# A change to a kernel

A Trainium2 kernel in raw Bass. Each change is traced through the code before it is run; then its result is given, and at the end why.

## The inputs

The reference program's inputs, by name, type and shape:

~~~text
L0_attn_hidden_states: float32 [8, 512, 128]
L0_attn_Wq: float32 [128, 128]
L0_attn_bq: float32 [128]
L0_attn_Wk: float32 [128, 128]
L0_attn_bk: float32 [128]
L0_attn_Wv: float32 [128, 128]
L0_attn_bv: float32 [128]
L0_attn_Wo: float32 [384, 128]
L0_attn_bo: float32 [128]
L0_attn_Wg: float32 [128, 3]
L0_attn_bg: float32 [3]
L0_attn_Wc: float32 [512, 128]
L0_attn_bc: float32 [128]
L0_attn_Ws: float32 [128, 1]
L0_attn_bs: float32 [1]
L0_ffn_Wq: float32 [1024, 128]
L0_ffn_keys: float32 [8, 32, 2, 64]
L0_ffn_W_down: float32 [8192, 128]
L0_ffn_W_up: float32 [8192, 128]
~~~

## The kernel

This version passes the check below. Parts that the changes do not touch are left out, as marked.

~~~python
from contextlib import ExitStack
import concourse.bass as bass
from concourse import mybir
from concourse.alu_op_type import AluOpType as ALU
F32 = mybir.dt.float32
ACT = mybir.ActivationFunctionType
AX_X = mybir.AxisListType.X
P = 128
RATIO = 4
SELECT_K = 64
WINDOW = 32
STEP_W = WINDOW // 2
N_HEADS = 16
COMP, SEL, WIN = range(3)
HEADS = 8
KEYS = 32
DKEY = 64
TOPK = 16
VECS = 2 * HEADS
ROW_LEN = [TOPK // (i + 1) for i in range(TOPK)]
CANDS = sum(ROW_LEN)
RUNS = []
# ... lines 23 to 33 left out
def program(nc, x, wq, bq, wk, bk, wv, bv, wo, bo, wg, bg, wc, bc, ws, bs,
            ffn_wq, ffn_keys, ffn_down, ffn_up, out):
    B, L, D = x.shape
    assert D == P and L % P == 0 and B % 2 == 0
    TB = L // P
    TILES = B * TB
# ... lines 40 to 44 left out
    SCALE = float((D // N_HEADS) ** -0.5)
    HK = HEADS * KEYS
    assert TB == 4 and BLOCKS == P and TB * WKEYS + CS <= 512 and 2 * HK <= 512
    ctx = ExitStack()
    with ctx:
        def sb(name, shape, dt=F32):
            return ctx.enter_context(nc.sbuf_tensor(name, shape, dt))
        def bank(name):
            return ctx.enter_context(nc.psum_tensor(name, [P, 512], F32))
        def sem(name):
            return ctx.enter_context(nc.semaphore(name))
        sim_bank = [bank(f"sim{i}") for i in range(2)]
        scratch = [bank(f"scratch{i}") for i in range(2)]
        s_bank = bank("s_bank")
# ... lines 59 to 64 stand in the diff
        neg_half = sb("neg_half", [P, TB])
        win_mask = sb("win_mask", [P, WKEYS])
        wq_sb, wk_sb, wv_sb = (sb(n, [P, D]) for n in ("wq_sb", "wk_sb", "wv_sb"))
        wc_sb = sb("wc_sb", [P, RATIO, D])
        wo_sb = sb("wo_sb", [P, 3, D])
        wz_sb = sb("wz_sb", [P, 4])
        bq_sb, bqs_sb, bk_sb, bv_sb, bc_sb = (sb(n, [P, 1]) for n in ("bq_sb", "bqs_sb", "bk_sb", "bv_sb", "bc_sb"))
        bz_sb = sb("bz_sb", [4, 1])
        bo_row = sb("bo_row", [1, D])
        fwq_sb = sb("fwq_sb", [P, HEADS, D])
        keys_sb = sb("keys_sb", [P, 2, P])
        keysT = sb("keysT", [P, HK])
        sim_w = sb("sim_w", [P, VECS * KEYS])
        down_sb = sb("down_sb", [CANDS, D])
        downT = sb("downT", [P, CANDS])
        up_sb = sb("up_sb", [CANDS, D])
# ... lines 81 to 95 stand in the diff
        gates = sb("gates", [P, TILES, 3])
        sc8 = sb("sc8", [B, L])
        sel_a = sb("sel_a", [B, L])
        sel_b = sb("sel_b", [B, L])
# ... lines 100 to 124 left out
        mv2 = sb("mv2", [P, TB, 2])
        var2 = sb("var2", [P, TB])
        rstd2 = sb("rstd2", [P, TB])
        prod2 = sb("prod2", [P, TB])
        nmr2 = sb("nmr2", [P, TB])
# ... lines 130 to 145 left out
        actT = sb("actT", [CANDS, L])
        tanh_f = sb("tanh_f", [P, TB, D])
        half_f = sb("half_f", [P, TB, D])
        y1 = sb("y1", [P, TB, D])
# ... lines 150 to 163 stand in the diff
        sim_ready, sim_top8, sim_used, top_done = sem("sim_ready"), sem("sim_top8"), sem("sim_used"), sem("top_done")
        shift_done, cand_ready = sem("shift_done"), sem("cand_ready")
        best8, best8_out, best_done, left_done = sem("best8"), sem("best8_out"), sem("best_done"), sem("left_done")
        exp_best, exp_done, den_done, rden_done = sem("exp_best"), sem("exp_done"), sem("den_done"), sem("rden_done")
        prob_done, wgt_done, c_ready, c_out = sem("prob_done"), sem("wgt_done"), sem("c_ready"), sem("c_out")
        act_done, f_ready, f_out = sem("act_done"), sem("f_ready"), sem("f_out")
        sel_step, rank_out, rankT_ready, rankT_out, pick_done = (
            sem(n) for n in ("sel_step", "rank_out", "rankT_ready", "rankT_out", "pick_done"))
        gate_exp, gate_step = sem("gate_exp"), sem("gate_step")
        s_ready, s_masked, max_done, p_exp, rinv_done, rgate_done, p_scaled = (
            sem(n) for n in ("s_ready", "s_masked", "max_done", "p_exp", "rinv_done", "rgate_done", "p_scaled"))
# ... lines 175 to 189 stand in the diff
        passed = {e: sem(f"passed_{i}") for i, e in enumerate(nc.engines)}
        def wait_reg(eng, signal, value):
# ... lines 192 to 224 stand in the diff
            sp.wait_ge(rank_out, 1)
            sp.dma_start(rank32[:, :], sel_rank[:, :].rearrange("b (t l) -> b t l", t=TB)).then_inc(y_stored, 16)
            load_tiles(1)
            with sp.Fori(2, B) as b:
                load_tiles(b)
                store_y(b - 2)
            store_y(B - 2)
            store_y(B - 1)
# ... lines 233 to 247 stand in the diff
                ins.then_inc(consts, 1)
                pool.wait_ge(consts, steps[0])
            step(nc.gpsimd.memset(ident[:, :], 0.0))
            step(nc.gpsimd.affine_select(out=ident[:, :], in_=ident[:, :], compare_op=ALU.not_equal, fill=1.0,
# ... lines 252 to 257 left out
            step(nc.gpsimd.memset(win_mask[:, :], TAKEN))
            for w in range(WPT):
# ... lines 260 to 276 stand in the diff
                if not (first and n < 1):
                    pool.wait_ge(cand_ready, n)
                nc.gpsimd.tensor_tensor(shifted[:, :, :], top[d][:, :, :],
                                        top[d][:, :, 0:1].to_broadcast([P, VECS, TOPK]),
                                        ALU.subtract).then_inc(shift_done, 1)
# ... lines 282 to 291 left out
            def weigh(n, j, first=False):
# ... lines 293 to 296 left out
                nc.gpsimd.tensor_tensor(prob[:, :, :], e_all[d][:, :, :], e_left[d][:, :, :],
                                        ALU.subtract).then_inc(prob_done, 1)
# ... lines 299 to 302 left out
                nc.gpsimd.tensor_tensor(wgt[d][:, :, :], prob[:, :, :],
                                        rden[d][:, :].unsqueeze(2).to_broadcast([P, HEADS, CANDS]),
                                        ALU.mult).then_inc(wgt_done, 1)
            def gelu_times_weights(b):
                pool.wait_ge(c_out, b + 1)
                nc.gpsimd.tensor_tensor(actT[:, :], geluT[:, bass.ts(b, L)], c_sb[:, :],
                                        ALU.mult).then_inc(act_done, 1)
            def scale_probs(b):
                pool.wait_ge(rinv_done, b + 1)
                nc.gpsimd.tensor_tensor(rgate[:, 0:TB], rinv[:, 0:TB], gates[:, bass.ts(b, TB), WIN], ALU.mult)
                nc.gpsimd.tensor_tensor(rgate[:, TB:TB + 2], rinv[:, TB:TB + 2],
                                        gates[:, bass.ds(b * TB, 1), COMP:SEL + 1].rearrange("p a g -> p (a g)"),
                                        ALU.mult).then_inc(rgate_done, 1)
                pool.wait_ge(rgate_done, b + 1)
                nc.gpsimd.tensor_tensor(p_win[:, :, :], p_win[:, :, :],
                                        rgate[:, 0:TB].unsqueeze(2).to_broadcast([P, TB, WKEYS]), ALU.mult)
                nc.gpsimd.tensor_tensor(p_cs[:, 0:BLOCKS], p_cs[:, 0:BLOCKS],
                                        rgate[:, TB:TB + 1].to_broadcast([P, BLOCKS]), ALU.mult)
                nc.gpsimd.tensor_tensor(p_cs[0:SELECT_K, BLOCKS:CS], p_cs[0:SELECT_K, BLOCKS:CS],
                                        rgate[0:SELECT_K, TB + 1:TB + 2].to_broadcast([SELECT_K, SELECT_K]),
# ... lines 323 to 335 stand in the diff
                pool.wait_ge(y_step, 3 * b + 1)
                nc.gpsimd.tensor_tensor(y2[:, :, :], y1[:, :, :], half_f[:, :, :], ALU.add).then_inc(y_step, 1)
                pool.wait_ge(y_step, 3 * b + 2)
                pool.wait_ge(s_done, b + 1)
                nc.gpsimd.tensor_tensor(y3[:, :, :], y2[:, :, :], s_norm[:, :, :], ALU.mult).then_inc(y_step, 1)
                pool.wait_ge(y_step, 3 * b + 3)
                pool.wait_ge(y_stored, 16 * (b + 1))
                nc.gpsimd.tensor_tensor(y_sb[:, :, :], y3[:, :, :], x_sb[:, bass.ts(b, TB), :],
                                        ALU.add).then_inc(y_done, 1)
# ... lines 345 to 351 stand in the diff
                    if j == 2 and not first:
                        gelu_times_weights(b - 1)
                    build_cands(n, j, first)
                    if j == 0 and not first:
# ... lines 356 to 361 stand in the diff
            weigh(TILES - 2, 0)
            norm2(B - 1)
            weigh(TILES - 1, 1)
            gelu_times_weights(B - 1)
# ... lines 366 to 405 stand in the diff
                if not (first and n < 2):
                    act.wait_ge(rden_done, n - 1)
                nc.scalar.activation(e_best[d][:, :, :], best[d][:, :, :], ACT.Exp).then_inc(exp_best, 1)
                if not (first and n < 2):
                    act.wait_ge(wgt_done, n - 1)
                nc.scalar.activation(e_all[d][:, :, :], cand[d][:, :, :], ACT.Exp)
                act.wait_ge(left_done, 2 * n + 2)
                nc.scalar.activation(e_left[d][:, :, :], left[d][:, :, :], ACT.Exp).then_inc(exp_done, 1)
            def unit(b, k, outs):
                act.wait_ge(unit_full, m_unit(b, k) + 1)
                for dst, cols, bias, scale in outs:
                    src = scratch[k % 2][0:dst.shape[0], cols:cols + dst.shape[1]]
# ... lines 418 to 421 left out
                last.then_inc(unit_out, 1)
            def norm_attention(b):
                act.wait_ge(norm2_ready, b + 1)
                for j in range(TB):
                    last = nc.scalar.activation(s_norm[:, j, :], out_bank[:, bass.ts(j, D)], ACT.Identity,
                                                bias=nmr2[:, j:j + 1], scale=rstd2[:, j:j + 1])
                last.then_inc(s_done, 1)
            def weights_out(b):
                act.wait_ge(c_ready, TB * b + TB)
                nc.scalar.activation(c_sb[:, :], c_bank[0:CANDS, :], ACT.Copy).then_inc(c_out, 1)
            def silu_parts(b):
                act.wait_ge(f_ready, b + 1)
                f_v = f_bank[:, :].rearrange("p (t d) -> p t d", t=TB)
                nc.scalar.activation(tanh_f[:, :, :], f_v, ACT.Tanh, scale=0.5)
                nc.scalar.activation(half_f[:, :, :], f_v, ACT.Copy, scale=0.5).then_inc(f_out, 1)
            def body(b, first=False):
                for j in range(TB):
                    n = TB * b + j
                    if not (first and n < 2):
                        exps(n - 2, j, first)
                    if j == 0:
                        act.wait_ge(unit_full, m_unit(b, U_QW) + 1)
                        overlap = bass.AP(scratch[U_QW % 2], 0, [[512, P], [STEP_W, L // WINDOW], [1, WINDOW]])
                        nc.scalar.activation(qw[:, :].rearrange("p (w t) -> p w t", t=WINDOW), overlap, ACT.Identity,
                                             bias=bqs_sb[:, 0:1], scale=SCALE).then_inc(unit_out, 1)
                        unit(b, U_KW, [(kw[:, :], 0, bk_sb, 1.0)])
                        unit(b, U_VW, [(vw[:, :], 0, bv_sb, 1.0)])
                        unit(b, U_COMP, [(csT[:, 0:BLOCKS], 0, bc_sb, 1.0)])
                    if j == 1:
# ... lines 451 to 454 left out
                        unit(b, U_QK, [(qcs[:, :], 0, bqs_sb, SCALE), (kcs[:, :], CS, bk_sb, 1.0)])
                        unit(b, U_V, [(vcs[:, :], 0, bv_sb, 1.0)])
                    if j == 2:
                        if not first:
# ... lines 459 to 464 stand in the diff
                                                 bias=nmax[:, g:g + 1], accum_out=rsum[:, g:g + 1])
                        nc.scalar.activation(p_cs[:, 0:BLOCKS], s_bank[:, TB * WKEYS:TB * WKEYS + BLOCKS], ACT.Exp,
                                             bias=nmax[:, TB:TB + 1], accum_out=rsum[:, TB:TB + 1])
                        nc.scalar.activation(p_cs[0:SELECT_K, BLOCKS:CS],
                                             s_bank[0:SELECT_K, TB * WKEYS + BLOCKS:TB * WKEYS + CS], ACT.Exp,
                                             bias=nmax[0:SELECT_K, TB + 1:TB + 2],
# ... lines 471 to 480 left out
            exps(TILES - 2, 0)
            norm_attention(B - 1)
            exps(TILES - 1, 1)
            weights_out(B - 1)
# ... lines 485 to 493 stand in the diff
                last.then_inc(counter, 1)
                wait_reg(dve, counter, before + 1)
                for j in range(TB):
                    last = nc.vector.bn_aggr(mv[:, j, :], st[:, j, :])
                last.then_inc(done, 1)
# ... lines 499 to 530 stand in the diff
                    dve.wait_ge(rden_done, n)
                dve.wait_ge(exp_best, n + 1)
                nc.vector.tensor_reduce(den[:, :], e_best[d][:, :, :], AX_X, ALU.add).then_inc(den_done, 1)
# ... lines 534 to 562 left out
            def take_best(n, j, first=False):
                d = j % 2
                halves = [range(h * HALF_H, (h + 1) * HALF_H) for h in range(2)]
                if not (first and n < 2):
                    dve.wait_ge(exp_best, n - 1)
                wait_reg(dve, cand_ready, n + 1)
                for hs in halves:
                    for h in hs:
                        last = nc.vector.max(best[d][:, h, 0:8], cand[d][:, h, :])
                    last.then_inc(best8, 1)
                if not (first and n < 1):
                    dve.wait_ge(left_done, 2 * n)
                for k, hs in enumerate(halves):
                    wait_reg(dve, best8, 2 * n + 1 + k)
                    for h in hs:
                        last = nc.vector.match_replace(out=crest[:, h, :], in_to_replace=best[d][:, h, 0:8],
                                                       in_values=cand[d][:, h, :], imm_value=TAKEN)
                    last.then_inc(best8_out, 1)
                for k, hs in enumerate(halves):
                    wait_reg(dve, best8_out, 2 * n + 1 + k)
                    for h in hs:
                        last = nc.vector.max(best[d][:, h, 8:16], crest[:, h, :])
                    last.then_inc(best_done, 1)
                if not (first and n < 2):
                    dve.wait_ge(exp_done, n - 1)
                for k, hs in enumerate(halves):
                    wait_reg(dve, best_done, 2 * n + 1 + k)
                    for h in hs:
                        last = nc.vector.match_replace(out=left[d][:, h, :], in_to_replace=best[d][:, h, 8:16],
                                                       in_values=crest[:, h, :], imm_value=TAKEN)
                    last.then_inc(left_done, 1)
# ... lines 594 to 596 left out
            def select_tokens():
                dve.wait_ge(sc8_in, 16)
                k = 0
                src, dst = sc8, sel_a
                for r in range(SELECT_K // 8):
                    k += 1
                    chain(k, nc.vector.max(sel_m[:, :], src[:, :]))
                    k += 1
                    chain(k, nc.vector.match_replace(out=dst[:, :], in_to_replace=sel_m[:, :],
                                                     in_values=src[:, :], imm_value=NO_SCORE))
                    src, dst = dst, (sel_b if dst is sel_a else sel_a)
                k += 1
                chain(k, nc.vector.tensor_scalar(sel_mask[:, :], src[:, :], NO_SCORE, None, ALU.is_equal))
                k += 1
                chain(k, nc.vector.tensor_tensor_scan(sel_cnt[:, :], sel_mask[:, :], zero_row[0:B, :], 0.0,
                                                      ALU.add, ALU.add))
                nc.vector.tensor_tensor(sel_rank[:, :], sel_cnt[:, :], sel_mask[:, :], ALU.mult).then_inc(rank_out, 1)
            def normalise_gates():
                dve.wait_ge(gate_exp, 1)
# ... lines 616 to 632 left out
            def maxima(b):
                dve.wait_ge(s_ready, b + 1)
                nc.vector.tensor_tensor(s_win[:, :, :], s_bank[:, 0:TB * WKEYS].rearrange("p (g k) -> p g k", g=TB),
                                        win_mask[:, :].unsqueeze(1).to_broadcast([P, TB, WKEYS]),
                                        ALU.add).then_inc(s_masked, 1)
                nc.vector.tensor_reduce(nmax[:, TB:TB + 1], s_bank[:, TB * WKEYS:TB * WKEYS + BLOCKS], AX_X, ALU.max,
                                        negate=True)
                nc.vector.tensor_reduce(nmax[0:SELECT_K, TB + 1:TB + 2],
                                        s_bank[0:SELECT_K, TB * WKEYS + BLOCKS:TB * WKEYS + CS], AX_X, ALU.max,
                                        negate=True)
                dve.wait_ge(s_masked, b + 1)
                nc.vector.tensor_reduce(nmax[:, 0:TB], s_win[:, :, :], AX_X, ALU.max, negate=True).then_inc(max_done, 1)
            def norm2_stats(b):
                dve.wait_ge(out_ready, b + 1)
                stats_of(lambda j: out_bank[:, bass.ts(j, D)], st2, mv2, stats2, b, mean2)
            def body(b, first=False):
                for j in range(TB):
# ... lines 650 to 673 stand in the diff
            with dve.Fori(1, B) as b:
                body(b)
            denominators(TILES - 2, 0, False)
            norm2_stats(B - 1)
            take_best(TILES - 1, 1)
            denominators(TILES - 1, 1, False)
        @block.tensor
# ... lines 681 to 719 stand in the diff
                    pe.wait_ge(sim_used, 2 * n - 2)
                mm(sim_bank[j % 2][:, :], xTc[:, j, :], sim_w[:, :], start=True, stop=True).then_inc(sim_ready, 1)
# ... lines 722 to 733 left out
            def project_windows(b):
                for k, w in ((U_QW, wq_sb), (U_KW, wk_sb), (U_VW, wv_sb)):
                    o = fill(m_unit(b, k), k % 2)
                    mm(o[:, 0:WTOK], w[:, :], xT_all[:, bass.ds(b * L, WTOK)],
                       start=True, stop=True).then_inc(unit_full, 1)
                o = fill(m_unit(b, U_COMP), U_COMP % 2)
                rows = xT_all[:, bass.ts(b, L)].rearrange("p (c r) -> p r c", r=RATIO)
                for r in range(RATIO):
                    last = mm(o[:, 0:BLOCKS], wc_sb[:, r, :], rows[:, r, :], start=(r == 0), stop=(r == RATIO - 1))
                last.then_inc(unit_full, 1)
            def project_selected(b):
# ... lines 745 to 750 left out
                last.then_inc(unit_full, 1)
                o = fill(m_unit(b, U_SELT), U_SELT % 2, m_unit(b, U_SEL))
                nc.tensor.transpose(o[:, 0:SELECT_K], xsel[:, :], ident[0:SELECT_K, 0:SELECT_K]).then_inc(unit_full, 1)
                o = fill(m_unit(b, U_QK), U_QK % 2, m_unit(b, U_SELT))
                mm(o[:, 0:CS], wq_sb[:, :], csT[:, :], start=True, stop=True)
                mm(o[:, CS:2 * CS], wk_sb[:, :], csT[:, :], start=True, stop=True).then_inc(unit_full, 1)
                o = fill(m_unit(b, U_V), U_V % 2)
# ... lines 758 to 764 stand in the diff
                    mm(s_bank[:, bass.ts(g, WKEYS)], qw[:, bass.ts(g, P)], kw[:, k0:k0 + WKEYS], start=True, stop=True)
                c0 = TB * WKEYS
                mm(s_bank[:, c0:c0 + BLOCKS], qcs[:, 0:BLOCKS], kcs[:, 0:BLOCKS], start=True, stop=True)
                mm(s_bank[0:SELECT_K, c0 + BLOCKS:c0 + CS], qcs[:, BLOCKS:CS], kcs[:, BLOCKS:CS],
                   start=True, stop=True).then_inc(s_ready, 1)
            def values_out(b):
# ... lines 771 to 774 left out
                last.then_inc(unit_full, 1)
                o = fill(m_unit(b, U_VWC), U_VWC % 2)
                mm(o[:, 0:D], vcs[:, 0:BLOCKS], wo_sb[:, COMP, :], start=True, stop=True)
                mm(o[0:SELECT_K, D:2 * D], vcs[:, BLOCKS:CS], wo_sb[:, SEL, :], start=True, stop=True).then_inc(unit_full, 1)
            def attention_out(b, first=False):
# ... lines 780 to 783 left out
                last.then_inc(unit_full, 1)
                o = fill(m_unit(b, U_PTC), U_PTC % 2)
                nc.tensor.transpose(o[:, 0:P], p_cs[:, 0:BLOCKS], ident[:, :])
                nc.tensor.transpose(o[0:SELECT_K, P:P + SELECT_K], p_cs[0:SELECT_K, BLOCKS:CS],
                                    ident[0:SELECT_K, 0:SELECT_K]).then_inc(unit_full, 1)
                pe.wait_ge(unit_out, m_unit(b, U_PTC) + 1)
                if not first:
                    pe.wait_ge(s_done, b)
                for j in range(TB):
# ... lines 793 to 795 left out
                    mm(o, ones_row[:, :], bo_row[:, :], start=False, stop=False)
                    if j == 0:
                        mm(o, pT_cs[:, 0, :], vwc[:, 0, :], start=False, stop=False)
# ... lines 799 to 808 stand in the diff
                        if first:
                            pe.wait_ge(y_stored, 16)
                            nc.tensor.transpose(f_bank[:, 0:TILES], rank32[:, :],
                                                ident[0:TILES, 0:TILES]).then_inc(rankT_ready, 1)
                        project_selected(b)
                        attention_scores(b, first)
                    if j == 2:
                        values_out(b)
                        if not first:
                            experts_out(b - 1)
# ... lines 819 to 838 stand in the diff
_INS = ["L0_attn_hidden_states", "L0_attn_Wq", "L0_attn_bq", "L0_attn_Wk", "L0_attn_bk", "L0_attn_Wv",
        "L0_attn_bv", "L0_attn_Wo", "L0_attn_bo", "L0_attn_Wg", "L0_attn_bg", "L0_attn_Wc", "L0_attn_bc",
# ... lines 841 to 856 left out
~~~

## The check

Each version is built for the chip and then run in the instruction-level simulator with its race detector on. The run must end, and the outputs must be finite and agree with the reference within bounds. A version can fail by a data race, a semaphore race, a deadlock, NaN or inf, wrong values, a read of memory that it has not written, or a refusal by the build. The simulator fills memory that was never written with NaN and refuses most reads of bytes that still belong to an earlier tile.

## Change 1, to the kernel above

~~~diff
--- before.py
+++ after.py
@@ -59,6 +59,7 @@
         out_bank = bank("out_bank")
         c_bank = bank("c_bank")
         f_bank = bank("f_bank")
+        h_bank = [c_bank, out_bank]
         ident = sb("ident", [P, P])
         ones_row = sb("ones_row", [1, P])
         rank_row = sb("rank_row", [P, SELECT_K])
@@ -81,15 +82,15 @@
         x_sb = sb("x_sb", [P, TILES, D])
         xn_all = sb("xn_all", [P, TILES, D])
         xT_all = sb("xT_all", [P, TILES * P])
-        xns = [sb(f"xns{i}", [P, TB, D]) for i in range(2)]
         xTc = sb("xTc", [P, TB, P])
-        st1 = sb("st1", [P, TB, 6])
+        st1 = [sb(f"st1_{i}", [P, TB, 6]) for i in range(2)]
         mv1 = [sb(f"mv1_{i}", [P, TB, 2]) for i in range(2)]
+        var1 = [sb(f"var1_{i}", [P, TB]) for i in range(2)]
         rstd1 = [sb(f"rstd1_{i}", [P, TB]) for i in range(2)]
+        prod1 = [sb(f"prod1_{i}", [P, TB]) for i in range(2)]
+        nmr1 = [sb(f"nmr1_{i}", [P, TB]) for i in range(2)]
         geluT = sb("geluT", [CANDS, TILES * P])
-        zs = [sb(f"zs{i}", [4, L]) for i in range(2)]
-        zrow = sb("zrow", [1, TILES * P])
-        zg = sb("zg", [P, TILES, 4])
+        zT_all = sb("zT_all", [4, TILES * P])
         gexp = sb("gexp", [P, TILES, 3])
         gsig = sb("gsig", [P, TILES, 3])
         gsum = sb("gsum", [P, TILES])
@@ -150,14 +151,16 @@
         y2 = sb("y2", [P, TB, D])
         y3 = sb("y3", [P, TB, D])
         y_sb = sb("y_sb", [P, TB, D])
-        x_first, x_rest = sem("x_first"), sem("x_rest")
+        x_in = [sem(f"x_in{i}") for i in range(3)]
         w_ffn, w_att, w_late = sem("w_ffn"), sem("w_att"), sem("w_late")
+        W_FFN, W_ATT, W_LATE = 3 + len(RUNS), 4, 10 + len(RUNS)
+        bqs_done = sem("bqs_done")
         consts = sem("consts")
         prep_pe, prep_dve = sem("prep_pe"), sem("prep_dve")
-        stats1, mean1, rstd1_done, xn_done = sem("stats1"), sem("mean1"), sem("rstd1_done"), sem("xn_done")
+        stats1, mean1, norm1_ready, xn_done = sem("stats1"), sem("mean1"), sem("norm1_ready"), sem("xn_done")
         pool_step = sem("pool_step")
-        xn_stored = [sem(f"xn_stored{i}") for i in range(2)]
-        z_stored = [sem(f"z_stored{i}") for i in range(2)]
+        xt_full, xt_out, h_full, gelu_done, z_full, z_out, zg_full, zg_out = (
+            sem(n) for n in ("xt_full", "xt_out", "h_full", "gelu_done", "z_full", "z_out", "zg_full", "zg_out"))
         sc8_in = sem("sc8_in")
         unit_full, unit_out = sem("unit_full"), sem("unit_out")
         tile_in = [sem(f"tile_in{j}") for j in range(TB)]
@@ -175,15 +178,11 @@
         out_ready, stats2, mean2, norm2_ready, s_done = (
             sem(n) for n in ("out_ready", "stats2", "mean2", "norm2_ready", "s_done"))
         y_step, y_done, y_stored = sem("y_step"), sem("y_done"), sem("y_stored")
-        A_UNITS = 4
-        A_XT, A_GELU, A_Z, A_ZG = range(A_UNITS)
         M_UNITS = 12
         (U_QW, U_KW, U_VW, U_COMP, U_SEL, U_SELT, U_QK, U_V,
          U_VWW, U_VWC, U_PTW, U_PTC) = range(M_UNITS)
-        def a_unit(b, k):
-            return A_UNITS * b + k
         def m_unit(b, k):
-            return A_UNITS * B + M_UNITS * b + k
+            return M_UNITS * b + k
         x_v = x.rearrange("b (t p) d -> p (b t) d", p=P)
         out_v = out.rearrange("b (t p) d -> p (b t) d", p=P)
         CONSTS = 4 + WPT
@@ -192,33 +191,32 @@
             eng.wait_ge(signal, value)
             if not isinstance(value, int):
                 eng.sem_inc(passed[eng.engine], 1)
+        def load_experts(eng, dst, src, signal):
+            for i0, rows, length, at in RUNS:
+                part = src[i0 * TOPK:(i0 + rows) * TOPK, :].rearrange("(i j) d -> i j d", j=TOPK)[:, 0:length, :]
+                eng.dma_start(dst[at:at + rows * length, :], part).then_inc(signal, 16)
         block = ctx.enter_context(nc.Block())
         @block.sync
         def _(sp):
-            sp.dma_start(x_sb[:, 0:2 * TB, :], x_v[:, 0:2 * TB, :]).then_inc(x_first, 16)
-            sp.dma_start(x_sb[:, 2 * TB:, :], x_v[:, 2 * TB:, :]).then_inc(x_rest, 16)
+            for i, (t0, t1) in enumerate(((0, TB), (TB, 2 * TB), (2 * TB, TILES))):
+                sp.dma_start(x_sb[:, t0:t1, :], x_v[:, t0:t1, :]).then_inc(x_in[i], 16)
+            for dst, src in ((wq_sb, wq), (wk_sb, wk), (wv_sb, wv)):
+                sp.dma_start(dst[:, :], src[:, :]).then_inc(w_late, 16)
+            for dst, src in ((bq_sb, bq), (bk_sb, bk), (bv_sb, bv), (bc_sb, bc)):
+                sp.dma_start(dst[:, :], src.rearrange("(n a) -> n a", a=1)).then_inc(w_late, 16)
+            sp.dma_start(wc_sb[:, :, :], wc.rearrange("(r p) n -> p r n", p=P)).then_inc(w_late, 16)
             sp.dma_start(wo_sb[:, :, :], wo.rearrange("(r p) n -> p r n", p=P)).then_inc(w_late, 16)
-            sp.dma_start(wc_sb[:, :, :], wc.rearrange("(r p) n -> p r n", p=P)).then_inc(w_late, 16)
             sp.dma_start(bo_row[:, :], bo.rearrange("(a n) -> a n", a=1)).then_inc(w_late, 16)
-            def store_pair(p):
-                for s in range(2):
-                    b = 2 * p + s
-                    sp.wait_ge(xn_done, b + 1)
-                    sp.dma_start(xn_all[:, bass.ts(b, TB), :], xns[s][:, :, :]).then_inc(xn_stored[s], 16)
-                    sp.wait_ge(unit_out, a_unit(b, A_Z) + 1)
-                    sp.dma_start(zrow[:, bass.ts(b, L)], zs[s][0:1, :]).then_inc(z_stored[s], 16)
+            load_experts(sp, up_sb, ffn_up, w_late)
             def load_tiles(b, reload=True):
                 for j in range(TB):
                     if reload:
                         sp.wait_ge(sim_ready, TB * (b - 1) + j + 1)
                     sp.dma_start(xTc[:, j, :], xT_all[:, bass.ds((TB * b + j) * P, P)]).then_inc(tile_in[j], 16)
-            store_pair(0)
+            sp.wait_ge(xt_out, 1)
             load_tiles(0, reload=False)
-            with sp.Fori(1, B // 2) as p:
-                store_pair(p)
-            for s in range(2):
-                sp.wait_ge(z_stored[s], 16 * (B // 2))
-            sp.dma_start(sc8[:, :], zrow[0:1, :].rearrange("a (b l) -> a b l", b=B)).then_inc(sc8_in, 16)
+            sp.wait_ge(z_out, B)
+            sp.dma_start(sc8[:, :], zT_all[0:1, :].rearrange("a (b l) -> a b l", b=B)).then_inc(sc8_in, 16)
             def store_y(b):
                 sp.wait_ge(y_done, b + 1)
                 sp.dma_start(out_v[:, bass.ts(b, TB), :], y_sb[:, :, :]).then_inc(y_stored, 16)
@@ -233,15 +231,6 @@
             sp.wait_ge(y_stored, 16 * (B + 1))
         @block.gpsimd
         def _(pool):
-            for half in range(2):
-                pool.dma_start(fwq_sb[half * DKEY:(half + 1) * DKEY, :, :],
-                               ffn_wq[bass.ts(half, HEADS * DKEY), :].rearrange("(h c) d -> c h d", h=HEADS)
-                               ).then_inc(w_ffn, 16)
-            pool.dma_start(keys_sb[:, :, :], ffn_keys.rearrange("(t h) k s c -> (h k) t (s c)", t=2)).then_inc(w_ffn, 16)
-            for dst, src in ((down_sb, ffn_down), (up_sb, ffn_up)):
-                for i0, rows, length, at in RUNS:
-                    part = src[i0 * TOPK:(i0 + rows) * TOPK, :].rearrange("(i j) d -> i j d", j=TOPK)[:, 0:length, :]
-                    pool.dma_start(dst[at:at + rows * length, :], part).then_inc(w_ffn, 16)
             steps = [0]
             def step(ins):
                 steps[0] += 1
@@ -260,17 +249,24 @@
                 step(nc.gpsimd.memset(win_mask[w * WINDOW:(w + 1) * WINDOW, w * STEP_W:w * STEP_W + WINDOW], 0.0))
             step(nc.gpsimd.iota(rank_row[:, :], pattern=[[1, SELECT_K]], base=1, channel_multiplier=0,
                                 allow_small_or_imprecise_dtypes=True))
-            def rstd_pair(p):
+            def norm_terms(mv, eps, var, rstd, prod, nmr, before, done):
+                nc.gpsimd.tensor_scalar(var[:, :], mv[:, :, 1], eps, None, ALU.add).then_inc(pool_step, 1)
+                pool.wait_ge(pool_step, before + 1)
+                nc.gpsimd.tensor_tensor(rstd[:, :], var[:, :], neg_half[:, :], ALU.pow).then_inc(pool_step, 1)
+                pool.wait_ge(pool_step, before + 2)
+                nc.gpsimd.tensor_tensor(prod[:, :], mv[:, :, 0], rstd[:, :], ALU.mult).then_inc(pool_step, 1)
+                wait_reg(pool, pool_step, before + 3)
+                nc.gpsimd.tensor_scalar(nmr[:, :], prod[:, :], -1.0, None, ALU.mult).then_inc(done, 1)
+            def norm1_pair(p, first=False):
                 for s in range(2):
                     b = 2 * p + s
+                    if not first:
+                        pool.wait_ge(xn_done, b - 1)
                     wait_reg(pool, mean1, b + 1)
-                    nc.gpsimd.tensor_scalar(rstd1[s][:, :], mv1[s][:, :, 1], 1e-5, None, ALU.add).then_inc(pool_step, 1)
-                    pool.wait_ge(pool_step, b + 1)
-                    nc.gpsimd.tensor_tensor(rstd1[s][:, :], rstd1[s][:, :], neg_half[:, :],
-                                            ALU.pow).then_inc(rstd1_done, 1)
-            rstd_pair(0)
+                    norm_terms(mv1[s], 1e-5, var1[s], rstd1[s], prod1[s], nmr1[s], 3 * b, norm1_ready)
+            norm1_pair(0, first=True)
             with pool.Fori(1, B // 2) as p:
-                rstd_pair(p)
+                norm1_pair(p)
             def build_cands(n, j, first):
                 d = j % 2
                 pool.wait_ge(top_done, 2 * n + 2)
@@ -323,13 +319,7 @@
                                         ALU.mult).then_inc(p_scaled, 1)
             def norm2(b):
                 wait_reg(pool, mean2, b + 1)
-                nc.gpsimd.tensor_scalar(var2[:, :], mv2[:, :, 1], 4e-6, None, ALU.add).then_inc(pool_step, 1)
-                pool.wait_ge(pool_step, B + 3 * b + 1)
-                nc.gpsimd.tensor_tensor(rstd2[:, :], var2[:, :], neg_half[:, :], ALU.pow).then_inc(pool_step, 1)
-                pool.wait_ge(pool_step, B + 3 * b + 2)
-                nc.gpsimd.tensor_tensor(prod2[:, :], mv2[:, :, 0], rstd2[:, :], ALU.mult).then_inc(pool_step, 1)
-                wait_reg(pool, pool_step, B + 3 * b + 3)
-                nc.gpsimd.tensor_scalar(nmr2[:, :], prod2[:, :], -1.0, None, ALU.mult).then_inc(norm2_ready, 1)
+                norm_terms(mv2, 4e-6, var2, rstd2, prod2, nmr2, 3 * B + 3 * b, norm2_ready)
             def finish_rows(b):
                 pool.wait_ge(f_out, b + 1)
                 nc.gpsimd.tensor_tensor(y1[:, :, :], half_f[:, :, :], tanh_f[:, :, :], ALU.mult).then_inc(y_step, 1)
@@ -345,7 +335,7 @@
             def body(b, first=False):
                 for j in range(TB):
                     n = TB * b + j
-                    if j == TB - 1:
+                    if j == TB - 1 and not first:
                         scale_probs(b)
                     if not (first and n < 2):
                         weigh(n - 2, j, first)
@@ -356,6 +346,8 @@
                         norm2(b - 1)
                     if j == TB - 1 and not first:
                         finish_rows(b - 1)
+                    if j == TB - 1 and first:
+                        scale_probs(b)
             body(0, first=True)
             with pool.Fori(1, B) as b:
                 body(b)
@@ -366,40 +358,48 @@
             finish_rows(B - 1)
         @block.scalar
         def _(act):
-            for dst, src in ((wq_sb, wq), (wk_sb, wk), (wv_sb, wv)):
-                act.dma_start(dst[:, :], src[:, :]).then_inc(w_att, 16)
+            act.dma_start(keys_sb[:, :, :], ffn_keys.rearrange("(t h) k s c -> (h k) t (s c)", t=2)).then_inc(w_ffn, 16)
+            for half in range(2):
+                act.dma_start(fwq_sb[half * DKEY:(half + 1) * DKEY, :, :],
+                              ffn_wq[bass.ts(half, HEADS * DKEY), :].rearrange("(h c) d -> c h d", h=HEADS)
+                              ).then_inc(w_ffn, 16)
+            load_experts(act, down_sb, ffn_down, w_ffn)
             act.dma_start(wz_sb[:, 0:1], ws[:, :]).then_inc(w_att, 16)
             act.dma_start(wz_sb[:, 1:4], wg[:, :]).then_inc(w_att, 16)
-            for dst, src in ((bq_sb, bq), (bk_sb, bk), (bv_sb, bv), (bc_sb, bc)):
-                act.dma_start(dst[:, :], src.rearrange("(n a) -> n a", a=1)).then_inc(w_att, 16)
             act.dma_start(bz_sb[0:1, :], bs.rearrange("(n a) -> n a", a=1)).then_inc(w_att, 16)
             act.dma_start(bz_sb[1:4, :], bg.rearrange("(n a) -> n a", a=1)).then_inc(w_att, 16)
-            act.wait_ge(w_att, 16 * 11)
-            nc.scalar.activation(bqs_sb[:, :], bq_sb[:, :], ACT.Copy, scale=SCALE)
-            def prologue_pair(p, first=False):
-                for s in range(2):
-                    b = 2 * p + s
-                    act.wait_ge(unit_full, a_unit(b, A_XT) + 1)
-                    nc.scalar.activation(xT_all[:, bass.ts(b, L)], scratch[A_XT % 2][:, :],
-                                         ACT.Copy).then_inc(unit_out, 1)
-                    act.wait_ge(unit_full, a_unit(b, A_GELU) + 1)
-                    nc.scalar.activation(geluT[:, bass.ts(b, L)], scratch[A_GELU % 2][0:CANDS, :],
-                                         ACT.Gelu).then_inc(unit_out, 1)
-                    act.wait_ge(unit_full, a_unit(b, A_Z) + 1)
-                    if not first:
-                        act.wait_ge(z_stored[s], 16 * p)
-                        act.wait_ge(unit_full, a_unit(b - 2, A_ZG) + 1)
-                    nc.scalar.activation(zs[s][:, :], scratch[A_Z % 2][0:4, :], ACT.Identity,
-                                         bias=bz_sb[:, 0:1]).then_inc(unit_out, 1)
-                    act.wait_ge(unit_full, a_unit(b, A_ZG) + 1)
-                    nc.scalar.activation(zg[:, bass.ts(b, TB), :],
-                                         scratch[A_ZG % 2][:, 0:4 * TB].rearrange("p (t g) -> p t g", t=TB),
-                                         ACT.Copy).then_inc(unit_out, 1)
-            prologue_pair(0, first=True)
-            with act.Fori(1, B // 2) as p:
-                prologue_pair(p)
-            act.wait_ge(unit_out, A_UNITS * B)
-            nc.scalar.activation(gexp[:, :, :], zg[:, :, 1:4], ACT.Exp, scale=-1.0).then_inc(gate_exp, 1)
+            act.wait_ge(w_att, 16 * W_ATT)
+            def norm_rows(b, s):
+                act.wait_ge(norm1_ready, b + 1)
+                for j in range(TB):
+                    t = bass.ds(TB * b + j, 1)
+                    last = nc.scalar.activation(xn_all[:, t, :].rearrange("p a d -> p (a d)"),
+                                                x_sb[:, t, :].rearrange("p a d -> p (a d)"), ACT.Identity,
+                                                bias=nmr1[s][:, j:j + 1], scale=rstd1[s][:, j:j + 1])
+                last.then_inc(xn_done, 1)
+            def take_out(b, s):
+                act.wait_ge(xt_full, b + 1)
+                nc.scalar.activation(xT_all[:, bass.ts(b, L)], scratch[s][:, :], ACT.Copy).then_inc(xt_out, 1)
+                act.wait_ge(h_full, b + 1)
+                nc.scalar.activation(geluT[:, bass.ts(b, L)], h_bank[s][0:CANDS, :], ACT.Gelu).then_inc(gelu_done, 1)
+                act.wait_ge(z_full, b + 1)
+                nc.scalar.activation(zT_all[:, bass.ts(b, L)], f_bank[0:4, :], ACT.Identity,
+                                     bias=bz_sb[:, 0:1]).then_inc(z_out, 1)
+            norm_rows(0, 0)
+            norm_rows(1, 1)
+            with act.Fori(0, B // 2 - 1) as p:
+                take_out(2 * p, 0)
+                norm_rows(2 * p + 2, 0)
+                take_out(2 * p + 1, 1)
+                norm_rows(2 * p + 3, 1)
+            take_out(B - 2, 0)
+            take_out(B - 1, 1)
+            act.wait_ge(w_late, 16 * W_LATE)
+            nc.scalar.activation(bqs_sb[:, :], bq_sb[:, :], ACT.Copy, scale=SCALE).then_inc(bqs_done, 1)
+            act.wait_ge(bqs_done, 1)
+            act.wait_ge(zg_full, 1)
+            nc.scalar.activation(gexp[:, :, :], s_bank[:, 0:4 * TILES].rearrange("p (t g) -> p t g", g=4)[:, :, 1:4],
+                                 ACT.Exp, scale=-1.0).then_inc(gate_exp, 1)
             def exps(n, j, first=False):
                 d = j % 2
                 act.wait_ge(best_done, 2 * n + 2)
@@ -459,6 +459,7 @@
                             weights_out(b - 1)
                         unit(b, U_VWW, [(vww[:, :, :].rearrange("p t d -> p (t d)"), 0, None, 1.0)])
                         unit(b, U_VWC, [(vwc[:, :, :].rearrange("p t d -> p (t d)"), 0, None, 1.0)])
+                    if j == (3 if first else 2):
                         act.wait_ge(max_done, b + 1)
                         for g in range(TB):
                             nc.scalar.activation(p_win[:, g, :], s_win[:, g, :], ACT.Exp,
@@ -485,9 +486,6 @@
             silu_parts(B - 1)
         @block.vector
         def _(dve):
-            dve.wait_ge(prep_pe, 1)
-            nc.vector.tensor_copy(keysT[:, :], f_bank[:, 0:HK])
-            nc.vector.tensor_copy(downT[:, :], c_bank[:, 0:CANDS]).then_inc(prep_dve, 1)
             def stats_of(src, st, mv, counter, before, done):
                 for j in range(TB):
                     last = nc.vector.bn_stats(st[:, j, :], src(j))
@@ -499,32 +497,22 @@
             def prologue_pair(p, first=False):
                 for s in range(2):
                     b = 2 * p + s
-                    if not first:
-                        dve.wait_ge(xn_done, 2 * p)
-                        wait_reg(dve, mean1, b)
-                    elif s == 1:
-                        dve.wait_ge(mean1, 1)
+                    if first:
+                        dve.wait_ge(x_in[s], 16)
+                    else:
+                        dve.wait_ge(norm1_ready, b - 1)
                     stats_of(lambda j: x_sb[:, bass.ds(TB * b + j, 1), :].rearrange("p a d -> p (a d)"),
-                             st1, mv1[s], stats1, b, mean1)
-                for s in range(2):
-                    b = 2 * p + s
-                    dve.wait_ge(rstd1_done, b + 1)
-                    if not first:
-                        dve.wait_ge(unit_full, a_unit(b - 2, A_XT) + 1)
-                        dve.wait_ge(xn_stored[s], 16 * p)
-                    for j in range(TB):
-                        last = nc.vector.tensor_scalar(
-                            xns[s][:, j, :], x_sb[:, bass.ds(TB * b + j, 1), :].rearrange("p a d -> p (a d)"),
-                            mv1[s][:, j, 0:1], rstd1[s][:, j:j + 1], ALU.subtract, ALU.mult)
-                    last.then_inc(xn_done, 1)
-            dve.wait_ge(x_first, 16)
+                             st1[s], mv1[s], stats1, b, mean1)
             prologue_pair(0, first=True)
-            dve.wait_ge(prep_pe, 2)
-            nc.vector.tensor_copy(sim_w[:, 0:HK], s_bank[:, 0:HK])
-            nc.vector.tensor_copy(sim_w[:, HK:2 * HK], out_bank[:, 0:HK]).then_inc(prep_dve, 1)
-            dve.wait_ge(x_rest, 16)
+            dve.wait_ge(prep_pe, 1)
+            nc.vector.tensor_copy(keysT[:, :], f_bank[:, 0:HK])
+            nc.vector.tensor_copy(downT[:, :], c_bank[:, 0:CANDS]).then_inc(prep_dve, 1)
+            dve.wait_ge(x_in[2], 16)
             with dve.Fori(1, B // 2) as p:
                 prologue_pair(p)
+            dve.wait_ge(prep_pe, 2)
+            nc.vector.tensor_copy(sim_w[:, 0:HK], sim_bank[0][:, 0:HK])
+            nc.vector.tensor_copy(sim_w[:, HK:2 * HK], sim_bank[1][:, 0:HK]).then_inc(prep_dve, 1)
             def denominators(n, j, first):
                 d = j % 2
                 if not (first and n < 1):
@@ -650,24 +638,24 @@
                     n = TB * b + j
                     tail = (lambda: denominators(n - 2, j, first)) if not (first and n < 2) else None
                     sort_scores(n, j, first, tail)
-                    if first and j == 0:
-                        dve.wait_ge(consts, CONSTS)
-                        select_tokens()
-                    if j == 0 and not first:
-                        norm2_stats(b - 1)
-                    if j == 2:
-                        maxima(b)
-                    if not (first and n < 1):
-                        take_best(n - 1, j - 1, first)
-                    if first and j == 1:
+                    if first and j == 2:
                         normalise_gates()
                         dve.wait_ge(rankT_ready, 1)
                         nc.vector.tensor_copy(rankT[:, :], f_bank[:, 0:TILES]).then_inc(rankT_out, 1)
                         dve.wait_ge(rankT_out, 1)
                         pick_matrix(0)
                     if j == 0 and not first:
+                        norm2_stats(b - 1)
+                    if j == (3 if first else 2):
+                        maxima(b)
+                    if not (first and n < 1):
+                        take_best(n - 1, j - 1, first)
+                    if first and j == 1:
+                        dve.wait_ge(consts, CONSTS)
+                        select_tokens()
+                    if j == 0 and not first:
                         pick_matrix(b)
-                    if j == 2:
+                    if j == (3 if first else 2):
                         dve.wait_ge(p_exp, b + 1)
                         nc.vector.reciprocal(rinv[:, :], rsum[:, :]).then_inc(rinv_done, 1)
             body(0, first=True)
@@ -681,39 +669,44 @@
         def _(pe):
             mm = nc.tensor.matmul
             pe.wait_ge(consts, CONSTS)
-            pe.wait_ge(w_ffn, 16 * (3 + 2 * len(RUNS)))
+            pe.wait_ge(w_ffn, 16 * W_FFN)
             for t in range(2):
                 nc.tensor.transpose(f_bank[:, bass.ts(t, P)], keys_sb[:, t, :], ident[:, :])
             nc.tensor.transpose(c_bank[:, 0:CANDS], down_sb[:, :], ident[0:CANDS, 0:CANDS]).then_inc(prep_pe, 1)
             pe.wait_ge(prep_dve, 1)
-            for half, dst in enumerate((s_bank, out_bank)):
+            for half, dst in enumerate(sim_bank):
                 for h in range(HEADS):
                     last = mm(dst[:, bass.ts(h, KEYS)], fwq_sb[half * DKEY:(half + 1) * DKEY, h, :],
                               keysT[half * DKEY:(half + 1) * DKEY, bass.ts(h, KEYS)], start=True, stop=True)
             last.then_inc(prep_pe, 1)
             def fill(u, parity, after=None):
-                wait_reg(pe, unit_out, u - 1)
+                if not (isinstance(u, int) and u < 2):
+                    wait_reg(pe, unit_out, u - 1)
                 if after is not None:
                     wait_reg(pe, unit_out, after + 1)
                 return scratch[parity]
-            def prologue_pair(p, first=False):
-                for s in range(2):
-                    b = 2 * p + s
-                    rows = xT_all[:, bass.ts(b, L)]
-                    if not (first and s == 0):
-                        pe.wait_ge(unit_out, a_unit(b, A_XT) - 1)
-                    pe.wait_ge(xn_done, b + 1)
-                    for j in range(TB):
-                        last = nc.tensor.transpose(scratch[0][:, bass.ts(j, P)], xns[s][:, j, :], ident[:, :])
-                    last.then_inc(unit_full, 1)
-                    pe.wait_ge(unit_out, a_unit(b, A_XT) + 1)
-                    mm(scratch[1][0:CANDS, :], downT[:, :], rows, start=True, stop=True).then_inc(unit_full, 1)
-                    mm(scratch[0][0:4, :], wz_sb[:, :], rows, start=True, stop=True).then_inc(unit_full, 1)
-                    wait_reg(pe, unit_out, a_unit(b, A_Z) + 1)
-                    for j in range(TB):
-                        last = nc.tensor.transpose(scratch[1][:, bass.ts(j, 4)], zs[s][:, bass.ts(j, P)],
-                                                   ident[0:4, 0:4])
-                    last.then_inc(unit_full, 1)
+            def transpose_rows(b):
+                pe.wait_ge(xn_done, b + 1)
+                if b >= 2:
+                    pe.wait_ge(xt_out, b - 1)
+                for j in range(TB):
+                    last = nc.tensor.transpose(scratch[b % 2][:, bass.ts(j, P)], xn_all[:, TB * b + j, :], ident[:, :])
+                last.then_inc(xt_full, 1)
+            def logits(b):
+                rows = xT_all[:, bass.ts(b, L)]
+                pe.wait_ge(xt_out, b + 1)
+                if b >= 2:
+                    pe.wait_ge(gelu_done, b - 1)
+                mm(h_bank[b % 2][0:CANDS, :], downT[:, :], rows, start=True, stop=True).then_inc(h_full, 1)
+                if b >= 1:
+                    pe.wait_ge(z_out, b)
+                    gate_columns(b - 1)
+                mm(f_bank[0:4, :], wz_sb[:, :], rows, start=True, stop=True).then_inc(z_full, 1)
+            def gate_columns(b):
+                for j in range(TB):
+                    t = TB * b + j
+                    last = nc.tensor.transpose(s_bank[:, bass.ts(t, 4)], zT_all[:, bass.ts(t, P)], ident[0:4, 0:4])
+                return last
             def scores(n, j, b, first=False):
                 pe.wait_ge(tile_in[j], 16 * (b + 1))
                 if not (first and n < 2):
@@ -758,7 +751,9 @@
                 mm(o[:, 0:CS], wv_sb[:, :], csT[:, :], start=True, stop=True).then_inc(unit_full, 1)
             def attention_scores(b, first=False):
                 pe.wait_ge(unit_out, m_unit(b, U_QK) + 1)
-                if not first:
+                if first:
+                    pe.wait_ge(gate_exp, 1)
+                else:
                     pe.wait_ge(p_exp, b)
                 for g in range(TB):
                     k0 = g * WPT * STEP_W
@@ -799,10 +794,11 @@
                         mm(o, pT_cs[0:SELECT_K, 1, :], vwc[0:SELECT_K, 1, :], start=False, stop=False)
                     last = mm(o, pT_win[:, j, :], vww[:, j, :], start=False, stop=True)
                 last.then_inc(out_ready, 1)
-            def body(b, first=False):
+            def body(b, first=False, last=False):
                 for j in range(TB):
                     n = TB * b + j
-                    scores(n, j, b, first)
+                    if not (last and j == TB - 1):
+                        scores(n + 1, (j + 1) % TB, b + (j + 1) // TB, first)
                     if j == 0:
                         project_windows(b)
                     if j == 1:
@@ -819,20 +815,25 @@
                     if j == 3:
                         attention_out(b, first)
                     if not (first and n < 2):
-                        if j == 2:
+                        if j == 2 and not first:
                             pe.wait_ge(c_out, b)
                         expert_weights(n - 2, (j + 2) % TB, first)
-            pe.wait_ge(w_att, 16 * 11)
-            prologue_pair(0, first=True)
-            with pe.Fori(1, B // 2) as p:
-                prologue_pair(p)
-            pe.wait_ge(w_late, 16 * 3)
-            for s in range(2):
-                pe.wait_ge(xn_stored[s], 16 * (B // 2))
-            pe.wait_ge(prep_dve, 2)
+            pe.wait_ge(w_att, 16 * W_ATT)
+            transpose_rows(0)
+            for b in range(B):
+                if b + 1 < B:
+                    transpose_rows(b + 1)
+                logits(b)
+                if b == 2:
+                    pe.wait_ge(prep_dve, 2)
+                    scores(0, 0, 0, True)
+            pe.wait_ge(z_out, B)
+            gate_columns(B - 1).then_inc(zg_full, 1)
+            pe.wait_ge(w_late, 16 * W_LATE)
             body(0, first=True)
-            with pe.Fori(1, B) as b:
+            with pe.Fori(1, B - 1) as b:
                 body(b)
+            body(B - 1, last=True)
             expert_weights(TILES - 2, 2)
             expert_weights(TILES - 1, 3)
             experts_out(B - 1)
~~~

### Trace

**Step 1. The hunks in order.**
- `h_bank = [c_bank, out_bank]` aliases two existing PSUM banks.
- SBUF: `xns`, `zs`, `zrow` and `zg` go. `st1`, `var1`, `prod1` and `nmr1` become or are added as pairs, and `zT_all` `[4, TILES*P]` is added.
- Semaphores: `x_in[3]`, `bqs_done`, `norm1_ready`, `xt_*`, `h_full`, `gelu_done`, `z_*` and `zg_full` are added, with the totals `W_FFN`, `W_ATT` and `W_LATE`. `m_unit` loses its `A_UNITS * B` offset.
- SP: three x loads, most weights on `w_late`, `load_tiles(0)` after `xt_out`, `sc8` read from `zT_all`.
- Pool: expert loads leave. `norm_terms` serves both norms. `scale_probs(0)` moves after `build_cands`.
- ACT: loads `keys_sb`, `fwq_sb` and `down_sb`, normalises rows, takes out three results per batch. `gexp` reads `s_bank`. The first score exponentials move to j = 3.
- DVE: statistics only in the prologue, `sim_w` from `sim_bank`. In the first body `select_tokens` moves after `take_best(0)`, gates and `pick_matrix(0)` move to j = 2, `maxima(0)` to j = 3.
- PE: unrolled prologue, `scores` one tile ahead, last body peeled.

**Step 2. DMA totals.** `w_ffn`: one keys load, two `fwq_sb` halves and `len(RUNS)` give `3 + len(RUNS)`. `w_att`: `ws`, `wg`, `bs`, `bg` give 4. `w_late`: 3 matrices, 4 biases, `wc`, `wo`, `bo`, then `len(RUNS)`, so `10 + len(RUNS)`. All three agree with the constants.

**Step 3. Norm chain.** For b = 0 Pool uses `pool_step` 1, 2, 3; for b = 1 it uses 4, 5, 6; the last of B ends at 3B. `norm2(0)` starts at `3 * B + 0`, so its first wait is 3B + 1. The counts agree. Could `mv1[0]` or `st1[0]` be overwritten early at b = 2? DVE waits `norm1_ready` ≥ 1, which batch 0's final Pool operation raises after its reads of `mv1[0]`. Could `nmr1[0]` be overwritten early? Pool waits `xn_done` ≥ 1, raised by ACT's last row of batch 0. Both close.

**Step 4. Prologue on PE and ACT.** PE runs T0, T1, L0, T2, L1, T3, L2. T2 waits `xn_done` ≥ 3, raised by `norm_rows(2)` after `take_out(0)`, which needs `h_full` and `z_full` 1 from L0. T3 likewise needs L1. No cycle appears.
Banks: T2 rewrites `scratch[0]` after `xt_out` ≥ 1; L2 rewrites `c_bank` after `gelu_done` ≥ 1; each z matmul after the first rewrites `f_bank` after `z_out` ≥ b. The first uses of `c_bank` and `f_bank` follow `prep_dve` ≥ 1. `gate_columns(b - 1)` reads `zT_all` after `z_out` ≥ b.

**Step 5. Can `prep_dve` ≥ 2 at b == 2 hang?** DVE must first finish every batch's statistics. After L2, ACT can finish `norm_rows(4)`, giving `xn_done` = 5. Pool then reaches batch 6, `norm1_ready` = 7, and DVE reaches batch 8. Whether this covers all batches depends on B. The names `sc8` (B rows) and `rank32` (TILES rows) suggest B = 8, where the last batch is 7. With that B the wait is met.

**Step 6. Bank reuse after the prologue.** `fill(0)` and `fill(1)` skip the wait. Could ACT still read `scratch`? `logits(B-1)` waited `xt_out` ≥ B. The Gelu of the last batch precedes the increment that completes `z_out` = B on ACT, and the Trainium skill page on the PSUM buffer gives ScalarE a strict FIFO queue, so `c_bank` and `out_bank` are read by then. `s_bank` is guarded by `pe.wait_ge(gate_exp, 1)`. These close.

**Step 7. Scores one tile ahead.** `scores(0)` runs in the prologue. Body 0 issues tiles 1, 2, 3, 4; a middle body issues 4b + 1 to 4b + 4; the last omits the tile past the end. `scores(4)` needs `tile_in[0]` at 32; SP's `load_tiles(1)` follows `rank_out` and needs `sim_ready` ≥ 1. Each tile is scored once.

**Step 8. The first DVE body.** j = 0 runs `sort_scores(0)`. j = 1 runs `sort_scores(1)`, `take_best(0)`, `select_tokens`. Does `take_best(0)` need PE's token work? It waits `cand_ready` ≥ 1, from Pool's `build_cands(0)`, which waits `top_done` ≥ 2. It does not. `rank_out` rises, SP copies `rank32`, PE passes `y_stored` ≥ 16 and raises `rankT_ready`.
At j = 2, `tail` is no longer `None`: n = 2, so it is `denominators(0, 2, True)`, handed to `sort_scores(2, ...)`. Only after that call come `normalise_gates()`, the copy of `rankT`, and `pick_matrix(0)`. Formerly `pick_matrix(0)` ran at j = 1, before any tail existed.

**Step 9. What does that tail need?** `denominators(0)` has `dve.wait_ge(exp_best, n + 1)`, so `exp_best` ≥ 1. The only increment is in ACT's `exps`. In ACT's body `if not (first and n < 2): exps(n - 2, j, first)` runs `exps(0)` first at j = 2. ACT must therefore finish its whole j = 1 section.

**Step 10. What does ACT's j = 1 need?** It includes `unit(b, U_QK, ...)`, which waits `unit_full` ≥ `m_unit(0, U_QK) + 1` = 7. PE raises that in `project_selected(0)`, after the unit `U_SEL` and after transposing `xsel`. The first lines of `project_selected`, which form the selected rows, are left out. Their input is the selection built by `pick_matrix(0)` from `rankT`, and `pick_done` is the semaphore for it. Could PE do without it? A selected-token product cannot precede the one-hot matrix made from the ranks.

**Step 11. Closing the chain.** DVE stands in `denominators(0)` waiting for `exp_best` ≥ 1. ACT stands at j = 1 waiting for the selected units. PE stands in `project_selected(0)` waiting for `pick_done`. `pick_matrix(0)` stands behind DVE's wait.
Could tile 2 break it? PE issues `scores(2)` at the top of its j = 1, so `sim_ready` = 3 is available and DVE does enter `sort_scores(2)`. Could Pool raise `exp_best`? It cannot; Pool itself would wait for exponentials. The body of `sort_scores` is left out, but `tail` has no other user, so its call lies inside.

**Step 12. Remaining first-body moves.** `maxima(0)` on DVE and the probability exponentials on ACT both move to j = 3, and Pool's `scale_probs(0)` moves behind them, so those three agree. ACT's `exps(0)` stayed at j = 2 behind the j = 1 units, so nothing compensates for the later `pick_matrix(0)`. In later batches `pick_matrix(b)` runs at j = 0, and its preceding tail needs exponentials that ACT issues at its own j = 0, so no such cycle exists there.

**Step 13. Weighing.** The prologue counts, banks and buffers hold. The cycle DVE → ACT → PE → DVE in batch 0 rests on wait values, not timing, so it would be met on every schedule, before any output row is stored. The unseen parts include the tail's call and the `pick_done` wait, both strongly implied by the printed names. The forecast is a deadlock.

Verdict before the run: it deadlocks (chance of passing: 10 in 100).

### Result

The version deadlocked.

~~~text
DeadlockException: Deadlock detected!
simulate(): machine quiescent with 20 timeline(s) still parked — deadlock:
  core 0 I-1281: parked on SemWait { wait: SyncWait { sync_type: semaphore, id: 140, ant_name: Some("exp_best"), wait_mode: sem_ge_imm, wait_value: Some(1), wait_reg: None }, receive_overhead_ns: 7 }
  core 0 I-2285: parked on SemWait { wait: SyncWait { sync_type: semaphore, id: 155, ant_name: Some("pick_done"), wait_mode: sem_ge_imm, wait_value: Some(1), wait_reg: None }, receive_overhead_ns: 12 }
  core 0 I-279: parked on SemWait { wait: SyncWait { sync_type: semaphore, id: 141, ant_name: Some("exp_done"), wait_mode: sem_ge_imm, wait_value: Some(1), wait_reg: None }, receive_overhead_ns: 35 }
  core 0 I-750: parked on SemWait { wait: SyncWait { sync_type: semaphore, id: 124, ant_name: Some("unit_full"), wait_mode: sem_ge_imm, wait_value: Some(5), wait_reg: None }, receive_overhead_ns: 8 }
[cut]
~~~

## Trying a fix

Step 11 found this cycle: `exp_best` ≥ 1 is DVE's tail, `pick_done` ≥ 1 PE's selection, `unit_full` ≥ 5 ACT's likely `U_SEL` wait, before step 10's 7, and `exp_done` ≥ 1 likely Pool's `weigh(0)`. The message is cut. With `exps(0)` left behind ACT's j = 1 units, `pick_matrix(0)` must precede the tail.

~~~diff
--- before.py
+++ after.py
@@ -638,5 +638,4 @@
                     n = TB * b + j
                     tail = (lambda: denominators(n - 2, j, first)) if not (first and n < 2) else None
-                    sort_scores(n, j, first, tail)
                     if first and j == 2:
                         normalise_gates()
@@ -645,4 +644,5 @@
                         dve.wait_ge(rankT_out, 1)
                         pick_matrix(0)
+                    sort_scores(n, j, first, tail)
                     if j == 0 and not first:
                         norm2_stats(b - 1)
~~~

`pick_matrix(0)` now needs only `rankT`. PE reaches that transpose after `scores(2)`, which needs `sim_used` ≥ 2 from tile 0. PE then feeds ACT's j = 1 units, `exps(0)` follows, and the tail's `exp_best` ≥ 1 can be met. At j = 3, `exps(1)` precedes ACT's `max_done` wait, so no second cycle appears there. No count or buffer changes. The remaining risk is a bad value in the new prologue, or a race past the parked waits, that the deadlock hid. Chance of passing: 85 in 100.

The patched version passed the check.

The run confirms that batch 0's cycle is gone; the patched version was not run on a chip. The patch cures the fault. It gives up the overlap of `sort_scores(2)` with the rank copy and transpose, and returns gates and `pick_matrix(0)` to before that sort. The end of j = 1, after `select_tokens()`, is the same place in DVE's program. "needs only `rankT`" is too narrow: `normalise_gates()` runs first and waits `gate_exp` ≥ 1. The `U_SEL` and `weigh(0)` readings rested on left-out lines.

## Why change 1 failed

An instruction moved to a later place in an engine's program inherits every wait now ahead of it, and none of those waits may depend on that instruction.

Before the change, `pick_matrix(0)` ran at DVE's j = 1, where `tail` is `None`, so no wait for `exp_best` stood before it.

By the code a chip would hang as well (not run): the Trainium skill's page on debugging hangs lists unsatisfiable semaphore waits as a cause.

The trace in hindsight. The forecast of the deadlock was right. Step 9 decided it, by placing `exps(0)` behind ACT's whole j = 1 section; steps 10 and 11 closed the cycle. Those two rested on left-out lines for the `pick_done` wait and the call of `tail`, and the parked waits bear out both. Step 5 inferred B = 8 from buffer names; the first run's parked waits belong to batch 0's body, and the patched version ran to the end, so the prologue stopped neither run.

To carry over. When a first-iteration block on one engine moves to a later step, list the waits it now stands behind, including those inside a callback such as `tail`. Check that the engine that must meet each wait does not need the moved block first, directly or through another engine, as ACT here needs it through PE.
